# A change to a kernel

A Trainium2 kernel in raw Bass. Each change is traced through the code before it is run; then its result is given, and at the end why.

## The inputs

The reference program's inputs, by name, type and shape:

~~~text
L0_attn_hidden_states: float32 [8, 512, 128]
L0_attn_attention_mask: float32 [4, 128]
L0_attn_rel_embeddings: float32 [64, 128]
L0_attn_Wq: float32 [128, 128]
L0_attn_bq: float32 [128]
L0_attn_Wk: float32 [128, 128]
L0_attn_bk: float32 [128]
L0_attn_Wv: float32 [128, 128]
L0_attn_bv: float32 [128]
L0_attn_Wo: float32 [128, 128]
L0_attn_bo: float32 [128]
L0_attn_ln_scale: float32 [128]
L0_attn_ln_bias: float32 [128]
L0_ffn_weight: float32 [128, 128]
L1_attn_Wz_f: float32 [128, 128]
L1_attn_bz_f: float32 [128]
L1_attn_Wh_f: float32 [128, 128]
L1_attn_bh_f: float32 [128]
L1_attn_Wz_b: float32 [128, 128]
L1_attn_bz_b: float32 [128]
L1_attn_Wh_b: float32 [128, 128]
L1_attn_bh_b: float32 [128]
L1_attn_W_out: float32 [256, 128]
L1_attn_b_out: float32 [128]
L1_ffn_w_router: float32 [128, 8]
L1_ffn_wi: float32 [8, 128, 512]
L1_ffn_wo: float32 [8, 512, 128]
L2_attn_context: float32 [2, 256, 96]
L2_attn_Wq: float32 [128, 1024]
L2_attn_Wk: float32 [96, 1024]
L2_attn_Wv: float32 [96, 1024]
L2_attn_Wout: float32 [1024, 128]
L2_attn_bout: float32 [128]
L2_ffn_W_r: float32 [128, 128]
L2_ffn_W_k: float32 [128, 128]
L2_ffn_W_v: float32 [128, 128]
L2_ffn_mu_r: float32 [128]
L2_ffn_mu_k: float32 [128]
L3_attn_qkv_w: float32 [384, 128]
L3_attn_qkv_b: float32 [384]
L3_attn_kn_g: float32 [8]
L3_attn_kn_b: float32 [8]
L3_attn_vn_g: float32 [8]
L3_attn_vn_b: float32 [8]
L3_attn_temperature: float32 [16, 1, 1]
L3_attn_attn_bias: float32 [16, 8, 8]
L3_attn_p1_w: float32 [128, 128]
L3_attn_p1_b: float32 [128]
L3_attn_p2_w: float32 [128, 128]
L3_attn_p2_b: float32 [128]
L3_ffn_norm_g: float32 [128]
L3_ffn_norm_b: float32 [128]
L3_ffn_slot_g: float32 [128]
L3_ffn_slot_b: float32 [128]
L3_ffn_scale: float32 [1]
L3_ffn_slot_embeds: float32 [16, 64, 128]
L3_ffn_Wg: float32 [16, 128, 256]
L3_ffn_bg: float32 [16, 256]
L3_ffn_Wu: float32 [16, 128, 256]
L3_ffn_bu: float32 [16, 256]
L3_ffn_Wd: float32 [16, 256, 128]
L3_ffn_bd: float32 [16, 128]
~~~

## The kernel

This version passes the check below. Parts that the changes do not touch are left out, as marked.

~~~python
import numpy as np
from contextlib import ExitStack
import concourse.bass as bass
from concourse import mybir
F32 = mybir.dt.float32
F32R = mybir.dt.float32r
BF = mybir.dt.bfloat16
ACT = mybir.ActivationFunctionType
ALU = mybir.AluOpType
AX = mybir.AxisListType
NB, NT, NH = 8, 32, 16
SEQ = 512
NBH = NB * NH
SLOTS = 6
ROW = 4 * 256 + 4 * 192
BACK_D = 960
BACK = BACK_D + 4 * 192
# ... lines 18 to 31 left out
def constants():
    c = {}
    c["ident"] = np.eye(128, dtype=np.float32)
# ... lines 35 to 63 left out
class Engine:
    def __init__(self, handle, own):
        self.e, self.own, self.n, self.seen = handle, own, 0, {}
    def wait_ge(self, sem, value):
        if value > self.seen.get(sem.name, 0):
            self.seen[sem.name] = value
            self.e.wait_ge(sem, value)
# ... lines 71 to 75 left out
class Arena:
    def __init__(self, nc, ar, at):
        self.nc, self.ar, self.at, self.top, self.n = nc, ar, at, 0, 0
# ... lines 79 to 84 left out
    def take(self, *dims, rows=128):
        n = int(np.prod(dims))
        ap = self.ar[0:rows, self.top:self.top + n]
        self.top += -(-n // 8) * 8
        assert self.top <= self.ar.shape[1], self.top
        return self.view(ap, dims)
# ... lines 91 to 144 left out
def program(nc, a, out):
    ctx = ExitStack()
    with ctx:
        def sem(name):
            return ctx.enter_context(nc.semaphore(name))
# ... lines 150 to 156 left out
        ident = sb("ident", [128, 128])
        NMV = sb("NMV", [128, NT, 2])
        ar_at = -(-nc.sbuf_base // 32) * 32
        AR = sb("AR", [128, 40700])
        XNr = nc.alloc_sbuf_tensor_at("XNr", [128, NT, 128], F32R, offset=xn_at)
        XTr = nc.alloc_sbuf_tensor_at("XTr", [128, NT * 128], F32R, offset=xt_at)
        PS = ctx.enter_context(nc.psum_tensor("PS", [128, 8, 512], F32))
        scr = nc.dram_tensor("scr", [SLOTS, 128 * ROW], F32, kind="Internal").ap()
        qsc = nc.dram_tensor("qsc", [2 * QSZ], BF, kind="Internal").ap()
        pgd = nc.dram_tensor("pgd", [128, 3, 256], BF, kind="Internal").ap()
        own = {k: sem("own_" + k) for k in ("pe", "dv", "ac", "po", "sp")}
        ld_id, ld_x, ld_pos = sem("ld_id"), sem("ld_x"), sem("ld_pos")
        ld = [sem(f"ld{k}") for k in range(4)]
        n_v, n_q, n_y, n_xd, n_xp, n_tr, n_xt = (sem("n_" + k) for k in ("v", "q", "y", "xd", "xp", "tr", "xt"))
# ... lines 171 to 175 left out
            if not known:
                stats(dv, mv[:, sl, :], t["st"][:, sl, :], X[:, sl, :])
            dv.settle()
            ts(dv, t["v"][:, sl], mv[:, sl, 1], 1e-5, None, ALU.add).then_inc(n_v, 1)
        def norm_scale(dv, L, t, c, pool, known):
            sl = slice(8 * c, 8 * c + 8)
            mv = NMV if known else t["mv"]
            dv.wait_ge(n_v, 4 * L + c + 1)
            dv.wait_ge(n_q, 4 * L + c + 1)
            newton(dv, t["y"][:, sl], t["v"][:, sl], t["tmp"][:, sl]).then_inc(n_y, 1)
            dv.wait_ge(n_y, 4 * L + c + 1)
            for i in range(8 * c, 8 * c + 8):
                if i % 8 not in pool:
                    ins = ts(dv, XN[:, i, :], X[:, i, :], mv[:, i, 0:1], t["y"][:, i:i + 1], ALU.subtract, ALU.mult)
            ins.then_inc(n_xd, 1)
        def norm_dv(dv, L, t, pool, known):
            for c in range(5):
                if c < 4:
                    norm_stats(dv, L, t, c, known)
                if c:
                    norm_scale(dv, L, t, c - 1, pool, known)
        def norm_po(po, L, t, pool, known):
            mv = NMV if known else t["mv"]
            for c in range(4):
                po.wait_ge(n_y, 4 * L + c + 1)
                for i in range(8 * c, 8 * c + 8):
                    if i % 8 in pool:
                        ts(po, XN[:, i, :], X[:, i, :], mv[:, i, 0:1], t["y"][:, i:i + 1], ALU.subtract, ALU.mult).then_inc(n_xp, 1)
        def norm_root(ac, L, t, c):
            sl = slice(8 * c, 8 * c + 8)
            ac.wait_ge(n_v, 4 * L + c + 1)
            act(ac, t["tmp"][:, sl], t["v"][:, sl], ACT.Sqrt).then_inc(n_q, 1)
        def norm_ac(ac, L, t):
            for c in range(4):
                norm_root(ac, L, t, c)
        def norm_xt1(ac, L, k, bank):
            ac.wait_ge(n_tr, 8 * L + k + 1)
            copy(ac, XT[:, k * 512:k * 512 + 512], PS[:, bank, :]).then_inc(n_xt, 1)
        def norm_xt(ac, L):
            for k in range(8):
                norm_xt1(ac, L, k, k)
        def norm_tr(pe, L, k, pooled, bank):
            pe.wait_ge(n_xd, 4 * L + k // 2 + 1)
            pe.wait_ge(n_xp, pooled)
            for j in range(4):
                ins = pe.e.transpose(PS[:, bank, j * 128:j * 128 + 128], XN[:, 4 * k + j, :], ident[:, :])
            ins.then_inc(n_tr, 1)
        def norm_pe(pe, L, n_pool):
            for k in range(8):
                norm_tr(pe, L, k, n_pool(k // 2), k)
        def tr(pe, out, in_):
            k = in_.shape[0]
            return pe.e.transpose(out, in_, ident[0:k, 0:k])
        A0 = Arena(nc, AR, ar_at)
        ptb = A0.take(5, 4, 512)
        wq, wk, wv, wo, sw = (A0.take(128) for _ in range(5))
        skm = A0.take(2, 2, 64)
        lnsc, lnb, bvt, bot = (A0.take(128) for _ in range(4))
        colb, pat, mask16, far, gdif = A0.take(2), A0.take(3), A0.take(16), A0.take(2), A0.take(1)
        relT, oh, bkt = ptb[:, 0, 0, 0:64], ptb[0:64, 0, 1, 0:258], ptb[0:64, 0, 2, 0:128]
        posk, PGF, PGR = ptb[0:64, 1, 0, 0:128], ptb[:, 1, 1, 0:256], ptb[:, 1, 2, 0:256]
        PGS = ptb[:, 1, 3, 0:384].bitcast(BF).rearrange("p (a s) -> p a s", a=3)
        zero = flat(ptb[:, 2, :, :])
        PGO = A0.take16(2, 16, 128)
        OPN = 3
        OP = [[A0.take16(4, 512) for _ in range(3)] for _ in range(OPN)]
        SEL, SELD = A0.take(2, 16, 4), A0.take(2, 16)
        XF = A0.take(3, 512)
        PARTS = [A0.take16(3, 512) for _ in range(3)]
        VA = [A0.take(4, 16, 9) for _ in range(2)]
        GG = [A0.take(ROW) for _ in range(3)]
        GC = [g[:, 0:1024].rearrange("p (f c) -> p f c", c=256) for g in GG]
        GD = [g[:, 1024:1792].rearrange("p (f c) -> p f c", c=192) for g in GG]
        XNf = XN[:, :, :].rearrange("p a b -> p (a b)")
        CD = [A0.take(BACK), XNf[:, 0:BACK], XNf[:, BACK:2 * BACK]]
        OS = XNf[:, 2 * BACK:2 * BACK + 512]
        G0A = [A0.take(2, 4, 16), XNf[:, 2 * BACK + 512:2 * BACK + 640].rearrange("p (x q h) -> p x q h", x=2, q=4)]
        PBN = 3
        PB = [A0.take(512) for _ in range(PBN)]
        TMP = [A0.take(4, 3, 64) for _ in range(2)]
# ... lines 256 to 261 stand in the diff
        nst4 = A0.take(4, 6)
        lst, lmv, ly, lv, ltmp = A0.take(4, 6), A0.take(4, 2), A0.take(4), A0.take(4), A0.take(4)
        NT0 = dict(st=flat(PB[0].rearrange("p (a b) -> p a b", b=1))[:, 0:192].rearrange("p (a b) -> p a b", b=6),
                   mv=PB[1][:, 0:64].rearrange("p (a b) -> p a b", b=2),
                   y=PB[2][:, 0:32], v=PB[2][:, 64:96], tmp=PB[2][:, 128:160])
# ... lines 267 to 273 stand in the diff
        pv_mm, os_c = sem("l0_pv"), sem("l0_os")
        m_mm, m_ac, m_dv, sp_a, sp_p = (sem("l0_" + k) for k in ("m_mm", "m_ac", "m_dv", "sp_a", "sp_p"))
        tn_v, tn_q, tn_n, t1_ok = (sem("l0_" + k) for k in ("tn_v", "tn_q", "tn_n", "t1"))
        qw = [sem(f"l0_qw{k}") for k in range(2)]
        opl = [sem(f"l0_opl{k}") for k in range(OPN)]
        wr = [sem(f"l0_wr{k}") for k in range(3)]
        rd = [sem(f"l0_rd{k}") for k in range(3)]
        STEPS0 = 4 * NBH + 20
        LAST = [30] * NB + [20]
        def small(u):
            b, r = divmod(u, 64)
            uses = []
            if b + 1 < NB and b < NB:
                uses += [(k, b + 1, 0) for k, at in (("q", 1), ("k", 3), ("far", 5), ("g0", 7), ("v", 20)) if r == at]
            if b < NB and r in (26, 42, 58):
                uses.append(("heads", b, (r - 26) // 16))
            if b >= 1:
                uses += [(k, b - 1, 3 if k == "heads" else 0)
                         for k, at in (("heads", 10), ("ct", 12), ("mo", 14), ("sw", 15)) if r == at]
            return uses
        order = [(k, 0, 0) for k in ("q", "k", "far", "g0", "v")]
        for u in range(STEPS0):
            order += small(u)
        number, emptied, n_ac, n_dv = {}, [], 0, 0
        for i, use in enumerate(order):
            number[use] = i
            if use[0] in ("q", "k", "far", "g0", "ct"):
                n_ac += 1
                emptied.append((m_ac, n_ac))
            else:
                n_dv += 1
                emptied.append((m_dv, n_dv))
        def loaded(en, G):
            en.wait_ge(opl[G % OPN], 96 * (G // OPN + 1))
        def l0_pe(pe):
            pe.wait_ge(ld_id, 16)
            pe.wait_ge(ld_pos, 64)
            mm(pe, PS[0:64, 7, 0:128], relT, wk, True, True).then_inc(set_mm, 1)
            pe.wait_ge(set_dv, 1)
            mm(pe, PS[:, 6, 0:256], posk, oh[:, 0:256], True, True)
            mm(pe, PS[:, 6, 256:258], posk, oh[:, 256:258], True, True).then_inc(set_mm, 1)
            def bank(use):
                i = number[use]
                if i:
                    pe.wait_ge(*emptied[i - 1])
                return PS[:, B_M, :]
            def small_mm(use):
                what, b, g = use
                ps = bank(use)
                if what in ("q", "k"):
                    ins = mm(pe, ps, wq if what == "q" else wk, XT[:, b * SEQ:b * SEQ + SEQ], True, True)
                elif what == "far":
                    pe.wait_ge(*emptied[number["q", b, 0]])
                    pe.wait_ge(*emptied[number["k", b, 0]])
                    pe.wait_ge(sel_ok, 1)
                    mm(pe, ps[0:64, :], SEL[:, 0].rearrange("p a b -> p (a b)"), XF[:, 0, :], True, False)
                    ins = mm(pe, ps[0:64, :], SEL[:, 1].rearrange("p a b -> p (a b)"), XF[:, 1, :], False, True)
                elif what == "g0":
                    pe.wait_ge(*emptied[number["k", b, 0]])
                    for x in range(2):
                        for q in range(4):
                            ins = mm(pe, ps[:, 64 * x + 16 * q:64 * x + 16 * q + 16], XF[:, x, q * 128:q * 128 + 128], SELD[:, x],
                                     True, True)
                elif what == "v":
                    for q in range(4):
                        i = b * 4 + q
                        ins = mm(pe, ps[:, q * 128:q * 128 + 128], XT[:, i * 128:i * 128 + 128], wv, True, True)
                elif what == "heads":
                    pe.wait_ge(os_c, 4 * b + g + 1)
                    for q in range(4):
                        ins = tr(pe, ps[:, q * 128:q * 128 + 128], OS[:, q * 128:q * 128 + 128])
                elif what == "ct":
                    pe.wait_ge(*emptied[number["heads", b, 3]])
                    for q in range(4):
                        ins = tr(pe, ps[:, q * 128:q * 128 + 128], CT[:, q, :, :, :].rearrange("p g h d -> p (g h d)"))
                elif what == "mo":
                    pe.wait_ge(*emptied[number["ct", b, 0]])
                    for q in range(4):
                        i = b * 4 + q
                        mm(pe, ps[:, q * 128:q * 128 + 128], CTT[:, q * 128:q * 128 + 128], wo, True, False)
                        ins = mm(pe, ps[:, q * 128:q * 128 + 128], XT[:, i * 128:i * 128 + 128], ident[:, :], False, True)
                else:
                    pe.wait_ge(sgn, 1)
                    for q in range(4):
                        i = b * 4 + q
                        ins = mm(pe, ps[:, q * 128:q * 128 + 128], XT[:, i * 128:i * 128 + 128], sw, True, True)
                ins.then_inc(m_mm, 1)
            def g_of(n, x):
                G, hh = divmod(n, 4)
                loaded(pe, G)
                pe.wait_ge(g_o, 2 * n + x)
                for q in range(4):
                    ins = mm(pe, PS[:, B_G, q * 128:q * 128 + 128], OP[G % OPN][x][:, hh, q * 128:q * 128 + 128],
                             PGO[:, x, n % 16, :], True, True)
                ins.then_inc(g_mm, 1)
            def scores(v):
                n, ib = divmod(v, 4)
# ... lines 371 to 392 stand in the diff
                T = PS[:, 3 + v % 2, :]
                pe.wait_ge(s_ex, v + 1)
                if v >= 2:
                    pe.wait_ge(to_a, v - 1)
                for jb in range(4):
                    ins = tr(pe, T[:, jb * 128:jb * 128 + 128], PB[v % PBN][:, jb * 128:jb * 128 + 128])
                ins.then_inc(t_mm, 1)
            def pv(G, jb):
                b, g = divmod(G, 4)
                OB = PS[:, B_PV, :]
                if jb == 0:
                    pe.wait_ge(to_a, 16 * G + 16)
                    pe.wait_ge(*emptied[number["v", b, 0]])
                    if G:
                        pe.wait_ge(os_c, G)
                for hh in range(4):
                    ins = mm(pe, OB[32 * hh:32 * hh + 9, :], VA[b % 2][:, jb, g * 4 + hh, :], ptb[:, (4 * G + hh) % 5, jb, :],
                             jb == 0, jb == 3)
                if jb == 3:
                    ins.then_inc(pv_mm, 1)
            norm_tr(pe, 0, 0, 1, 0)
            norm_tr(pe, 0, 1, 1, 1)
            pe.wait_ge(ld[0], 12 * 16)
            pe.wait_ge(set_dv, 4)
            pe.wait_ge(n_xt, 1)
            for what in ("q", "k", "far", "g0", "v"):
                small_mm((what, 0, 0))
            for k in range(2, 8):
                if k >= 4:
                    pe.wait_ge(n_xt, k - 3)
                norm_tr(pe, 0, k, k // 2 + 1, k % 4)
            pe.wait_ge(pg_r, 12 * 16)
            pe.wait_ge(dv_init, GG_0)
            for n in range(4):
                g_of(n, 0)
                g_of(n, 1)
            pe.wait_ge(n_xt, 8)
            for u in range(STEPS0):
                n, ib = divmod(u, 4)
                for use in small(u):
                    small_mm(use)
                if ib in (0, 2) and n + 4 < NBH:
                    g_of(n + 4, ib // 2)
                if n < NBH:
                    scores(u)
                G, r = divmod(u - 21, 16)
                if 0 <= G < 4 * NB and r < 4:
                    pv(G, r)
                if 0 <= u - 4 < 4 * NBH:
                    p_tr(u - 4)
        def l0_dv(dv):
            dv.e.memset(zero, 0.0).then_inc(dv_init, 1)
            dv.wait_ge(ld_pos, 64)
            dv.wait_ge(set_mm, 1)
            tt(dv, posk, PS[0:64, 7, 0:128], bkt, ALU.add).then_inc(set_dv, 1)
            for k in range(3):
                dv.e.memset(GG[k], 0.0).then_inc(dv_init, 1)
            dv.wait_ge(set_mm, 2)
            dv.e.tensor_copy(PGF[:, 0:128], PS[:, 6, 0:128]).then_inc(set_dv, 1)
            ts(dv, PGF[:, 128:256], PS[:, 6, 128:256], SC, None, ALU.mult).then_inc(set_dv, 1)
            dv.e.tensor_copy(far, PS[:, 6, 256:258]).then_inc(set_dv, 1)
            dv.wait_ge(set_ac, 1)
            dv.wait_ge(set_dv, 4)
            tt(dv, PGR, PGF, PGS[:, 0], ALU.subtract).then_inc(set_dv, 1)
            dv.e.memset(PS[:, B_PV, :], 0.0).then_inc(dv_init, 1)
            dv.wait_ge(ld_x, 16)
            norm_stats(dv, 0, NT0, 0, False)
            dv.wait_ge(set_dv, 5)
            dv.wait_ge(set_ac, 2)
            tt(dv, PGS[:, 2], PGR, PGS[:, 1], ALU.subtract).then_inc(set_dv, 1)
            dv.wait_ge(ld[0], 12 * 16)
            ts(dv, colb[:, 0:1], colb[:, 0:1], SC, None, ALU.mult).then_inc(set_dv, 1)
            norm_scale(dv, 0, NT0, 0, (7,), False)
            norm_stats(dv, 0, NT0, 1, False)
            dv.step(dv.e.memset(SEL, 0.0))
            dv.settle()
            for x in range(2):
                for y in range(2):
                    dv.step(ts(dv, SEL[:, x, :, 2 * x + y], mask16, far[:, y:y + 1], None, ALU.mult))
            dv.step(tt(dv, gdif, far[:, 0:1], far[:, 1:2], ALU.subtract))
            dv.settle()
            dv.step(ts(dv, SEL[:, 1], SEL[:, 1], SC, None, ALU.mult))
            dv.step(ts(dv, SELD[:, 0], mask16, gdif, None, ALU.mult))
            dv.settle()
            ts(dv, SELD[:, 1], SELD[:, 0], SC, None, ALU.mult).then_inc(sel_ok, 1)
            def pattern(k):
                dv.wait_ge(dv_init, PT_0)
                for x in range(3):
                    ts(dv, flat(OP[k][x]), zero, pat[:, x:x + 1], None, ALU.add).then_inc(op_init, 1)
            norm_scale(dv, 0, NT0, 1, (7,), False)
            norm_stats(dv, 0, NT0, 2, False)
            pattern(0)
            norm_scale(dv, 0, NT0, 2, (7,), False)
            norm_stats(dv, 0, NT0, 3, False)
            pattern(1)
            norm_scale(dv, 0, NT0, 3, (7,), False)
            pattern(2)
            def v_out(b):
                dv.wait_ge(m_mm, number["v", b, 0] + 1)
                dv.wait_ge(po_init, VA_0)
                if b >= 2:
                    dv.wait_ge(pv_mm, 4 * (b - 1))
                tt(dv, VA[b % 2][:, :, :, 0:8], PS[:, B_M, :].rearrange("p (q h d) -> p q h d", q=4, h=16),
                   bc(bvt.rearrange("p (h d) -> p h d", h=16).unsqueeze(1), [128, 4, 16, 8]), ALU.add).then_inc(m_dv, 1)
            def g_out(n, x):
                dv.wait_ge(g_mm, 2 * n + x + 1)
                dv.wait_ge(p_cr, 3 * n + 1)
                dv.wait_ge(dv_init, GG_0)
                if n >= 3:
                    dv.wait_ge(wr[n % 3], 16 * (n // 3))
                dst = GC[n % 3][:, :, 64:192] if x == 0 else GD[n % 3][:, :, 0:128]
                step = TMP[n % 2][:, :, x:x + 2, :].rearrange("p f a c -> p f (a c)")
                tt(dv, dst, quarters(PS[:, B_G, :]), step, ALU.add).then_inc(g_o, 1)
            def add(v):
                n, ib = divmod(v, 4)
                S = PS[:, v % 3, :]
                lo, hi = max(0, 128 * ib - 64), min(512, 128 * ib + 192)
                o = 64 - 128 * ib
                dv.wait_ge(s_mm, v + 1)
                dv.wait_ge(rd[n % 3], 16 * (n // 3 + 1))
                tt(dv, S[:, lo:hi], S[:, lo:hi], CD[n % 3][:, 256 * ib + lo + o:256 * ib + hi + o], ALU.add).then_inc(s_ad, 1)
                dv.wait_ge(s_ad, v + 1)
                if v >= 8:
                    dv.wait_ge(s_ex, v - 7)
                minus_max(dv, MX[:, v % 8:v % 8 + 1], S).then_inc(s_mx, 1)
            def heads_out(b, g):
                ps = PS[:, B_M, :].rearrange("p (q h r) -> p q h r", q=4, h=4)
                dv.wait_ge(m_mm, number["heads", b, g] + 1)
                dv.settle()
                dv.step(dv.e.reciprocal(RD, ps[:, :, :, 8]))
                dv.settle()
                if b and g == 0:
                    dv.wait_ge(m_mm, number["ct", b - 1, 0] + 1)
# ... lines 526 to 554 left out
            for u in range(STEPS0 + 1):
                n, ib = divmod(u, 4)
                b, r = divmod(u, 64)
                if 0 <= u - 1 < 4 * NBH:
                    add(u - 1)
                if ib in (1, 3) and n + 4 < NBH:
                    g_out(n + 4, ib // 2)
# ... lines 562 to 570 left out
        def l0_ac(ac):
# ... lines 572 to 586 left out
                elif what == "far":
                    copy(ac, XF[0:64, 2, :], ps[0:64, :]).then_inc(m_ac, 1)
                else:
                    act(ac, XF[:, k, :], ps, ACT.Identity, bias=colb[:, k:k + 1], scale=1.0 if k else SC).then_inc(m_ac, 1)
            def split_ac(b, k, half):
                n = 64 if k == 2 else 128
                P, x, tmp = PARTS[k][0:n], XF[0:n, k, :], XR[0:n]
                if half == 0:
                    ac.wait_ge(*emptied[number[("q", "k", "far")[k], b, 0]])
                    if b:
                        ac.wait_ge(qw[(b - 1) % 2], 208 * ((b - 1) // 2 + 1))
                    copy(ac, P[:, 0], x).then_inc(sp_a, 1)
                else:
                    ac.wait_ge(sp_p, 6 * b + 2 * k + 1)
                    copy(ac, P[:, 1], tmp).then_inc(sp_a, 1)
            def exp(v):
                ac.wait_ge(s_mx, v + 1)
                if v >= PBN:
                    ac.wait_ge(t_mm, v - PBN + 1)
                act(ac, PB[v % PBN], PS[:, v % 3, :], ACT.Exp, bias=MX[:, v % 8:v % 8 + 1]).then_inc(s_ex, 1)
            def p_out(v):
                n, ib = divmod(v, 4)
                ac.wait_ge(t_mm, v + 1)
                if n >= 5:
                    ac.wait_ge(pv_mm, (n - 5) // 4 + 1)
                copy(ac, ptb[:, n % 5, :, ib * 128:ib * 128 + 128], quarters(PS[:, 3 + v % 2, :])).then_inc(to_a, 1)
            def os_out(G):
                ac.wait_ge(pv_mm, G + 1)
                if G:
                    ac.wait_ge(m_mm, number["heads", (G - 1) // 4, (G - 1) % 4] + 1)
                copy(ac, OS, PS[:, B_PV, :]).then_inc(os_c, 1)
            def ct_out(b):
                ac.wait_ge(m_mm, number["ct", b, 0] + 1)
                ac.wait_ge(t1_ok, b)
                copy(ac, CTT, PS[:, B_M, :]).then_inc(m_ac, 1)
            xf_out("q", 0)
            xf_out("k", 0)
            split_ac(0, 0, 0)
            norm_root(ac, 0, NT0, 1)
            xf_out("far", 0)
            split_ac(0, 0, 1)
            xf_out("g0", 0)
            split_ac(0, 1, 0)
            norm_root(ac, 0, NT0, 2)
            norm_xt1(ac, 0, 1, 1)
            norm_xt1(ac, 0, 2, 2)
            norm_xt1(ac, 0, 3, 3)
            split_ac(0, 1, 1)
            norm_root(ac, 0, NT0, 3)
            split_ac(0, 2, 0)
            norm_xt1(ac, 0, 4, 0)
            norm_xt1(ac, 0, 5, 1)
            split_ac(0, 2, 1)
            norm_xt1(ac, 0, 6, 2)
            norm_xt1(ac, 0, 7, 3)
            act(ac, sw, sw, ACT.Sign).then_inc(sgn, 1)
            for u in range(STEPS0 + 1):
                n, ib = divmod(u, 4)
                b, r = divmod(u, 64)
                if 0 <= u - 2 < 4 * NBH:
                    exp(u - 2)
                if 0 <= u - 5 < 4 * NBH:
                    p_out(u - 5)
                if b + 1 < NB and b < NB:
                    if r in (2, 4, 6, 8):
                        xf_out(("q", "k", "far", "g0")[r // 2 - 1], b + 1)
                    if r in (7, 10, 13, 16, 19, 22):
                        split_ac(b + 1, (r - 7) // 6, (r - 7) // 3 % 2)
                G, k = divmod(u - 25, 16)
                if k == 0 and 0 <= G < 4 * NB:
                    os_out(G)
                if b >= 1:
                    if r == 13:
                        ct_out(b - 1)
                    if r == 17:
                        ac.wait_ge(tn_v, b)
                        act(ac, ltmp, lv, ACT.Sqrt).then_inc(tn_q, 1)
        def l0_po(po):
            po.e.memset(PGO, 0.0).then_inc(po_init, 1)
            for k in range(2):
# ... lines 667 to 672 stand in the diff
                po.wait_ge(sp_a, 6 * b + 2 * k + 1 + half)
                po.wait_ge(sp_p, 6 * b + 2 * k + half)
                if half == 0:
                    tt(po, tmp, x, P[:, 0], ALU.subtract).then_inc(sp_p, 1)
                else:
                    tt(po, P[:, 2], tmp, P[:, 1], ALU.subtract).then_inc(sp_p, 1)
            def corr(n):
                b, h = divmod(n, 16)
                step = G0A[b % 2][:, :, :, h:h + 1]
                po.wait_ge(*emptied[number["g0", b, 0]])
                if n >= 2:
                    po.wait_ge(g_o, 2 * (n - 1))
                band = TMP[n % 2][:, :, 0::2, :].rearrange("p f x c -> p x f c")
                tt(po, band, bc(skm[:, 0].unsqueeze(2), [128, 2, 4, 64]), bc(step, [128, 2, 4, 64]), ALU.mult).then_inc(p_cr, 1)
            def beside(n):
                step = G0A[n // 16 % 2][:, :, :, n % 16:n % 16 + 1]
                if n >= 3:
                    po.wait_ge(wr[n % 3], 16 * (n // 3))
                for x, dst in ((0, GC[n % 3][:, :, 0:64]), (1, GD[n % 3][:, :, 128:192])):
                    tt(po, dst, bc(skm[:, 1, x].unsqueeze(1), [128, 4, 64]), bc(step[:, x], [128, 4, 64]), ALU.mult).then_inc(p_cr, 1)
            def tail(b):
                xs = slice(b * 4, b * 4 + 4)
                po.wait_ge(tn_n, b + 1)
                po.step(tt(po, T1, T1, bc(lnsc.unsqueeze(1), [128, 4, 128]), ALU.mult))
                po.settle()
                po.step(tt(po, T1, T1, bc(lnb.unsqueeze(1), [128, 4, 128]), ALU.add))
                po.settle()
                po.wait_ge(*emptied[number["sw", b, 0]])
                tt(po, X[:, xs, :], X[:, xs, :], T1, ALU.add).then_inc(t1_ok, 1)
            def norm7(c):
                po.wait_ge(n_y, c + 1)
                i = 8 * c + 7
                ts(po, XN[:, i, :], X[:, i, :], NT0["mv"][:, i, 0:1], NT0["y"][:, i:i + 1], ALU.subtract, ALU.mult).then_inc(n_xp, 1)
            norm7(0)
            for k in range(3):
                split(0, k, 0)
                norm7(k + 1)
                split(0, k, 1)
            po.wait_ge(ld[0], 12 * 16)
            po.wait_ge(po_init, TMP_0)
            po.wait_ge(dv_init, GG_0)
            for n in range(5):
                corr(n)
                beside(n)
            for u in range(STEPS0 + 1):
                n, ib = divmod(u, 4)
                b, r = divmod(u, 64)
                if ib == 1 and n + 5 < NBH:
                    corr(n + 5)
                if ib == 3 and n + 5 < NBH:
                    beside(n + 5)
                if b + 1 < NB and b < NB and r in (8, 11, 14, 17, 20, 23):
                    split(b + 1, (r - 8) // 6, (r - 8) // 3 % 2)
                if b >= 1 and r == LAST[b] - 4 + 3 * (b == NB):
                    tail(b - 1)
        def l0_sp(sp):
            sp.wait_ge(set_dv, 6)
            sp.wait_ge(set_ac, 2)
            sp.e.dma_start(pgd, PGS).then_inc(pg_w, 16)
            sp.wait_ge(pg_w, 16)
            sp.wait_ge(po_init, PGO_0)
            for k, parts in enumerate(((0, 1, 2, 0, 1, 0), (0, 0, 0, 1, 1, 2))):
                for x, part in enumerate(parts):
                    src = bass.AP(pgd.tensor, part * 256 + k * 128, [[768, 8], [8 * 768, 16], [1, 128]])
                    sp.e.dma_start(PGO[8 * x:8 * x + 8, k], src).then_inc(pg_r, 16)
            def q_write(b, k):
                base = b % 2 * QSZ + k * 16 * 48 * 512
                sp.wait_ge(sp_p, 6 * b + 2 * k + 2)
                sp.wait_ge(sp_a, 6 * b + 2 * k + 2)
                if b >= 2:
                    loaded(sp, 4 * (b - 2) + 2)
                    loaded(sp, 4 * (b - 2) + 3)
                if k == 2:
                    sp.e.dma_start(bass.AP(qsc.tensor, base, [[1536, 64], [1, 1536]]),
                                   flat(PARTS[2][0:64])).then_inc(qw[b % 2], 16)
                    return
                for x, part in enumerate((0, 0, 0, 1, 1, 2) if k == 0 else (0, 1, 2, 0, 1, 0)):
                    sp.e.dma_start(bass.AP(qsc.tensor, base + x * 8 * 512, [[48 * 512, 16], [512, 8], [1, 512]]),
                                   PARTS[k][:, part, :]).then_inc(qw[b % 2], 16)
            def load_group(G):
                b, g = divmod(G, 4)
                o, base, done = OP[G % OPN], b % 2 * QSZ, opl[G % OPN]
                rows = lambda k: bass.AP(qsc.tensor, base + (k * 16 + 4 * g) * 48 * 512, [[512, 48], [48 * 512, 4], [1, 512]])
# ... lines 756 to 760 left out
                sp.e.dma_start(o[0][0:48], rows(0)).then_inc(done, 16)
                sp.e.dma_start(o[0][48:54], bass.AP(qsc.tensor, far_, [[512, 6], [6144, 4], [1, 512]])).then_inc(done, 16)
                for x in (1, 2):
                    sp.e.dma_start(o[x][0:48], rows(1)).then_inc(done, 16)
                    sp.e.dma_start(o[x][54:57], bass.AP(qsc.tensor, far_ + (1 + x) * 1536, [[512, 3], [6144, 4], [1, 512]])
                                   ).then_inc(done, 16)
            def write(n):
                sp.wait_ge(g_o, 2 * n + 2)
                sp.wait_ge(p_cr, 3 * n + 3)
                if n >= SLOTS:
                    sp.wait_ge(rd[(n - SLOTS) % 3], 16 * ((n - SLOTS) // 3 + 1))
                sp.e.dma_start(bass.AP(scr.tensor, n % SLOTS * 128 * ROW, [[ROW, 128], [1, ROW]]), GG[n % 3]).then_inc(wr[n % 3], 16)
            def read(n):
# ... lines 774 to 779 left out
                sp.e.dma_start(CD[n % 3], src).then_inc(rd[n % 3], 16)
# ... lines 781 to 790 left out
            for u in range(4 * NBH):
                n, ib = divmod(u, 4)
# ... lines 793 to 795 left out
                if u % 16 == 2 and u // 16 + 2 < NBH // 4:
                    load_group(u // 16 + 2)
                if ib == 1 and n + 2 < NBH:
                    read(n + 2)
                if ib == 3 and n + 4 < NBH:
                    write(n + 4)
        def after_l0(en):
            en.wait_ge(s_mm, 4 * NBH)
# ... lines 804 to 809 left out
            en.wait_ge(p_cr, 3 * NBH)
# ... lines 811 to 826 left out
        HT = [A1.take(4, 512) for _ in range(2)]
# ... lines 828 to 832 left out
        on_po, cx_dv, u_mm, a_ac, g_dv, gz_po, sc_dv, bo_po, so_mm, so_dv = (
            sem("l1_" + k) for k in ("ones", "c1x", "u_mm", "sig", "g_dv", "gz_po", "scan", "bout", "so_mm", "so_dv"))
        rt_mm, rt_dv, rt_ac = (sem("l1_rt_" + k) for k in ("mm", "dv", "ac"))
        xh_ac, xl_po, d_dv, di_mm, xin_ac = (sem("l1_" + k) for k in ("xh", "xl", "d", "di_mm", "xin"))
        up_mm, ge_ac, dn_mm, eo_dv = (sem("l1_" + k) for k in ("up_mm", "gelu", "dn_mm", "eo"))
        cd_dv, cd_po, ct_mm, cc_ac, cm_mm, cx1_dv = (sem("l1_" + k) for k in ("cd_dv", "cd_po", "ct_mm", "cc", "cm_mm", "cx"))
# ... lines 839 to 843 left out
        def l1_pe(pe):
# ... lines 845 to 901 left out
            def down(e):
                pv_ = PS[:, 4 + e % 2 * 2:6 + e % 2 * 2, :].rearrange("p k (g c) -> p (k g) c", c=128)
                rows, H = slice(64 * (e % 2), 64 * (e % 2) + 64), HT[e % 2]
# ... lines 905 to 907 left out
                for g, f in [(g + x, f) for g in range(4) for f in range(4) for x in (0, 4)]:
                    ins = mm(pe, pv_[rows, g, :], H[:, f, g * 64:g * 64 + 64], wo2[:, e, f, :], f == 0, f == 3)
# ... lines 910 to 945 left out
        def l1_dv(dv):
# ... lines 947 to 1002 left out
            def scan(u):
                rv = slice(None, None, -1) if u % 2 else slice(None)
                H = H_[u % 4]
# ... lines 1006 to 1031 left out
            for e in range(8):
                rows = slice(64 * (e % 2), 64 * (e % 2) + 64)
                pv_ = PS[:, 4 + e % 2 * 2:6 + e % 2 * 2, :].rearrange("p k (g c) -> p (k g) c", c=128)
                dv.wait_ge(dn_mm, e + 1)
                dv.e.tensor_copy(EO1[rows, e // 2, :, :], pv_[rows, :, :]).then_inc(eo_dv, 1)
# ... lines 1037 to 1049 left out
        def l1_ac(ac):
# ... lines 1051 to 1056 left out
            for u in range(16):
                d = u % 2
                p0, p1 = PS[:, 2 * u % 4, :], PS[:, (2 * u + 1) % 4, :]
# ... lines 1060 to 1063 left out
                act(ac, A_[u % 3], p0, ACT.Sigmoid, bias=c1x[:, 2 * d:2 * d + 1], scale=-1.0).then_inc(a_ac, 1)
                act(ac, Z_[u % 3], p0, ACT.Sigmoid, bias=c1[:, 2 * d:2 * d + 1]).then_inc(a_ac, 1)
                ac.wait_ge(u_mm, 2 * u + 2)
                act(ac, G_[u % 3], p1, ACT.Sigmoid, bias=c1[:, 2 * d + 1:2 * d + 2]).then_inc(a_ac, 1)
# ... lines 1068 to 1126 left out
        ctxT = A2.take(512, rows=96)
        wkT, wvT, wqT, wout2 = A2.take(8, 96), A2.take(8, 96), A2.take(8, 128), A2.take(8, 128)
        GU = [A2.take(1024, rows=96) for _ in range(2)]
# ... lines 1130 to 1139 left out
        gu_mm, gu_ac, mv_mm, mv_ac, mv_dv, mu_dv, xh2_ac, xl2_dv = (
            sem("l2_" + k) for k in ("gu_mm", "gu_ac", "mv_mm", "mv_hi", "mv_lo", "mu", "xh", "xl"))
        s2_mm, s2_mx, s2_ex, s2_rc, nd_dv, nd_po, t2_mm, hi2_ac, lo2_dv, pv2_mm, oc2_ac = (
            sem("l2_" + k) for k in ("s_mm", "s_mx", "s_ex", "s_rc", "nd_dv", "nd_po", "t_mm", "hi", "lo", "pv", "oc"))
        mi_mm, mi_dv, fz_po, fx_ac, fx_dv, fk_po, fr_ac, fo_po = (
            sem("l2_" + k) for k in ("mi_mm", "mi_dv", "fz", "fx_ac", "fx_dv", "fk", "fr", "fo"))
# ... lines 1146 to 1154 left out
        def l2_pe(pe):
# ... lines 1156 to 1185 left out
            def p_tr(v):
                T = PS[:, 3 + v % 2, :]
                pe.wait_ge(*normed(v))
                if v >= 2:
                    pe.wait_ge(lo2_dv, v - 1)
                for jb in range(4):
                    ins = tr(pe, T[:, jb * 128:jb * 128 + 128], PB2[v % 4][:, jb * 128:jb * 128 + 128])
                ins.then_inc(t2_mm, 1)
# ... lines 1194 to 1223 left out
            for u in range(STEPS2):
                if 0 <= u - 5 < NV2:
                    p_tr(u - 5)
# ... lines 1227 to 1234 left out
        def l2_dv(dv):
# ... lines 1236 to 1280 left out
            def lo(v):
# ... lines 1282 to 1297 left out
            for u in range(STEPS2 + 2):
# ... lines 1299 to 1301 left out
                if 0 <= u - 7 < NV2:
                    lo(u - 7)
# ... lines 1304 to 1322 left out
        def l2_ac(ac):
# ... lines 1324 to 1347 left out
            def hi(v):
# ... lines 1349 to 1359 left out
            for u in range(STEPS2):
# ... lines 1361 to 1363 left out
                if 0 <= u - 6 < NV2:
                    hi(u - 6)
# ... lines 1366 to 1457 left out
        f_pe, f_dv, f_ac, f_po = (sem("l3_front_" + k) for k in ("pe", "dv", "ac", "po"))
        s3_mm, s3_mx, s3_ex, s3_rc, nd3_dv, nd3_po, t3_mm, hi3_ac, lo3_dv, pv3_mm, so3_ac = (
            sem("l3_" + k) for k in ("s_mm", "s_mx", "s_ex", "s_rc", "nd_dv", "nd_po", "t_mm", "hi", "lo", "pv", "slots"))
        wg_ld, wd_ld = [sem(f"l3_wg{k}") for k in range(3)], [sem(f"l3_wd{k}") for k in range(3)]
        pr_ac, pr_po, up3_mm, ge3_ac, gg_dv, dn3_mm, eo3_dv, eh_ac, el_po = (
            sem("l3_" + k) for k in ("pr_ac", "pr_po", "up", "gelu", "gg", "dn", "eo", "eh", "el"))
        c_mj, c_ot, c_dn, c_tr, c_x = (sem("l3_c_" + k) for k in ("mj", "ot", "dn", "tr", "x"))
        o_st = sem("out_st")
        F_PE = {0: "q", 1: "kv0", 2: "kv1", 14: "km", 17: "kq", 19: "p1", 21: "p2", 28: "tr"}
        F_DV = {2: "kv0", 3: "kv1", 4: "s1", 8: "v1", 10: "vn", 15: "km", 18: "ta", 22: "x2", 23: "nv", 25: "xn", 30: "lo"}
        F_AC = {1: "qt", 7: "sq", 9: "root", 20: "gelu", 24: "root2", 29: "hi", 30: "xnh"}
        F_PO = {0: "x1", 5: "vs", 11: "gb", 26: "ngb", 31: "lo"}
# ... lines 1470 to 1479 left out
        def f_empty(en, use):
            what, b = use
            if what in ("q", "p1"):
                en.wait_ge(f_ac, cnt_ac["qt" if what == "q" else "gelu", b])
            else:
                en.wait_ge(f_dv, cnt_dv[{"kv0": "kv0", "kv1": "kv1", "km": "km", "kq": "ta", "p2": "x2", "tr": "lo",
# ... lines 1486 to 1491 left out
        def l3_pe(pe):
# ... lines 1493 to 1495 left out
            def front(what, b):
# ... lines 1497 to 1515 left out
                elif what == "p1":
# ... lines 1517 to 1531 left out
            def scores(v):
                b, p = divmod(v, 8)
                sl, sp_ = slice(b * SEQ, b * SEQ + SEQ), slice(p * 128, p * 128 + 128)
                pe.wait_ge(f_dv, max(cnt_dv["lo", b], cnt_dv["slo1", 0]))
                pe.wait_ge(f_ac, max(cnt_ac["hi", b], cnt_ac["shi1", 0]))
# ... lines 1537 to 1539 left out
            def p_tr(v):
                T = PS[:, 2 + v % 2, :]
                if v % 4 == 1:
                    pe.wait_ge(nd3_po, v // 4 + 1)
                else:
                    pe.wait_ge(nd3_dv, v - (v + 2) // 4 + 1)
                if v >= 2:
                    pe.wait_ge(lo3_dv, v - 1)
                for jb in range(4):
                    ins = tr(pe, T[:, jb * 128:jb * 128 + 128], PB3[v % 4][:, jb * 128:jb * 128 + 128])
                ins.then_inc(t3_mm, 1)
            def pv(g, j):
# ... lines 1552 to 1554 left out
                if j == 0:
# ... lines 1556 to 1558 left out
                    pe.wait_ge(f_po, cnt_po["lo", b])
# ... lines 1560 to 1564 left out
            for u in range(STEPS3):
                v = u - LEAD
                if 0 <= v - 5 < NV3:
                    p_tr(v - 5)
# ... lines 1569 to 1575 left out
        def l3_dv(dv):
# ... lines 1577 to 1583 left out
            def front(what, b):
# ... lines 1585 to 1641 left out
                elif what == "lo":
                    sl = slice(b * SEQ, b * SEQ + SEQ)
                    dv.wait_ge(f_ac, cnt_ac["hi", b])
# ... lines 1645 to 1675 left out
            def lo(v):
# ... lines 1677 to 1691 left out
            for u in range(STEPS3):
                v = u - LEAD
                if 0 <= v - 7 < NV3:
                    lo(v - 7)
# ... lines 1696 to 1703 left out
        def l3_ac(ac):
# ... lines 1705 to 1709 left out
            def front(what, b):
# ... lines 1711 to 1724 left out
                elif what == "gelu":
                    ac.wait_ge(f_pe, cnt_pe["p1", b])
                    if b + 1 < NB:
                        ac.wait_ge(f_dv, cnt_dv["v1", b + 1])
                    ins = act(ac, HG, PS[:, f_bank["p1", b], :], ACT.Gelu, bias=cols3[:, 1:2])
# ... lines 1730 to 1732 left out
                elif what == "hi":
# ... lines 1734 to 1746 left out
            def hi(v):
# ... lines 1748 to 1758 left out
            for u in range(STEPS3):
                v = u - LEAD
                if 0 <= v - 6 < NV3:
                    hi(v - 6)
# ... lines 1763 to 1826 left out
        def ex_pe(pe):
            def up(e):
                H = HV[e % 2]
# ... lines 1830 to 1839 left out
            def down(e):
                rows = slice(64 * (e % 2), 64 * (e % 2) + 64)
# ... lines 1842 to 1846 left out
                for g, f in [(g + x, f) for g in range(4) for f in range(2) for x in (0, 4)]:
                    ins = mm(pe, pv_[rows, g, :], GB[e % 2][:, f, g * 64:g * 64 + 64], WD[e % 3][:, f, :], f == 0, f == 1)
# ... lines 1849 to 1854 left out
        def ex_dv(dv):
            dv.wait_ge(ld[3], NL3 + 16)
            def eo(e):
                rows = slice(64 * (e % 2), 64 * (e % 2) + 64)
                pv_ = PS[:, 4 + e % 2 * 2:6 + e % 2 * 2, :].rearrange("p k (g c) -> p (k g) c", c=128)
                dv.wait_ge(dn3_mm, e + 1)
                tt(dv, EO[rows, e // 2, :, :], pv_[rows, :, :], bc(bd[rows, e // 2, :].unsqueeze(1), [64, 8, 128]),
# ... lines 1862 to 1871 left out
        def ex_ac(ac):
            def prep(e):
                H = HV[e % 2]
# ... lines 1875 to 1895 left out
        def ex_po(po):
            def prep(e):
                H = HV[e % 2]
# ... lines 1899 to 1919 left out
        def co_pe(pe):
# ... lines 1921 to 1926 left out
            def p_tr(v):
                T = PS[:, 4 + v % 2, :]
                pe.wait_ge(s3_ex, NV3 + v + 1)
                if v >= 2:
                    pe.wait_ge(lo3_dv, NV3 + v - 1)
                for jb in range(4):
                    ins = tr(pe, T[:, jb * 128:jb * 128 + 128], PBC[v % 3][:, jb * 128:jb * 128 + 128])
                ins.then_inc(t3_mm, 1)
# ... lines 1935 to 1947 left out
            for u in range(NVC + 13):
                if 0 <= u - 4 < NVC:
                    p_tr(u - 4)
# ... lines 1951 to 1961 left out
        def co_dv(dv):
# ... lines 1963 to 1974 left out
            def lo(v):
# ... lines 1976 to 1995 left out
            for u in range(NVC + 13):
                if 0 <= u - 6 < NVC:
                    lo(u - 6)
# ... lines 1999 to 2006 left out
        def co_ac(ac):
# ... lines 2008 to 2013 left out
            def hi(v):
# ... lines 2015 to 2020 left out
            for u in range(NVC + 13):
                if 0 <= u - 5 < NVC:
                    hi(u - 5)
# ... lines 2024 to 2085 left out
        def run_sp(g):
            sp = Engine(g, own["sp"])
            sp.e.dma_start(ident[:, :], a["ident"]).then_inc(ld_id, 16)
# ... lines 2089 to 2173 left out
~~~

## The check

Each version is built for the chip and then run in the instruction-level simulator with its race detector on. The run must end, and the outputs must be finite and agree with the reference within bounds. A version can fail by a data race, a semaphore race, a deadlock, NaN or inf, wrong values, a read of memory that it has not written, or a refusal by the build. The simulator fills memory that was never written with NaN and refuses most reads of bytes that still belong to an earlier tile.

## Change 1, to the kernel above

~~~diff
--- before.py
+++ after.py
@@ -256,6 +256,7 @@
         CT = A0.take(4, 4, 4, 8)
         RD = A0.take(4, 4)
         MX = A0.take(8)
+        Z64 = A0.take(64, rows=64)
         T1 = A0.take(4, 128)
         XR = A0.take(512)
         CTT = flat(T1)
@@ -267,7 +268,7 @@
         B_PV, B_G, B_M = 5, 6, 7
         dv_init, po_init, op_init = sem("dv_init"), sem("po_init"), sem("op_init")
         PT_0, GG_0 = 1, 5
-        PGO_0, VA_0, TMP_0 = 1, 3, 5
+        PGO_0, VA_0, TMP_0, Z_0 = 1, 3, 5, 6
         sgn, set_mm, set_dv, set_ac, sel_ok, pg_w, pg_r = (sem("set_" + k) for k in ("sgn", "mm", "dv", "ac", "sel", "pgw", "pgr"))
         s_mm, s_ad, s_mx, s_ex, t_mm, to_a = (sem("l0_" + k) for k in ("s_mm", "s_ad", "s_mx", "s_ex", "t_mm", "to_a"))
         g_mm, g_o, p_cr = (sem("l0_" + k) for k in ("g_mm", "g_o", "p_cr"))
@@ -371,22 +372,30 @@
                 G, hh = divmod(n, 4)
                 OQ, OL, OU = OP[G % OPN]
                 S = PS[:, v % 3, :]
-                DB = lambda jb, lo, hi: CD[n % 3][:, BACK_D + 192 * jb + lo:BACK_D + 192 * jb + hi]
+                DB = lambda jb, lo, hi, p0=0, p1=128: CD[n % 3][p0:p1, BACK_D + 192 * jb + lo:BACK_D + 192 * jb + hi]
                 loaded(pe, G)
                 if v >= 3:
                     pe.wait_ge(s_ex, v - 2)
                 pe.wait_ge(rd[n % 3], 16 * (n // 3 + 1))
                 q = OQ[:, hh, ib * 128:ib * 128 + 128]
-                pe.e.matmul(S[:, 128 * ib:128 * ib + 128], DB(ib, 64, 192), ident[:, :], start=True, stop=True, is_transpose=True)
+                if ib < 3:
+                    jb = ib + 1
+                    band(S[:, 128 * jb:128 * jb + 64], DB(jb, -64, 64, 0, 64), ident[0:64, 0:64], True)
+                    if ib == 0:
+                        pe.wait_ge(po_init, Z_0)
+                        band(S[0:64, 0:64], Z64, ident[0:64, 0:64], True)
+                else:
+                    band(S[:, 384:512], DB(3, 64, 192), ident[:, :], True)
                 if ib:
                     jb = ib - 1
-                    add(S[0:64, 128 * jb + 64:128 * jb + 128], DB(jb, 192, 256), ident[:, 64:128], False)
+                    band(S[0:64, 128 * jb + 64:128 * jb + 128], DB(jb, 192, 256, 64, 128), ident[64:128, 64:128], ib < 3)
                 if ib < 3:
-                    jb = ib + 1
-                    add(S[64:128, 128 * jb:128 * jb + 64], DB(jb, 0, 64), ident[:, 0:64], False)
+                    band(S[:, 128 * ib:128 * ib + 128], DB(ib, 64, 192), ident[:, :], False)
                 if ib:
                     add(S[:, 0:128 * ib], q, OL[:, hh, 0:128 * ib], True)
                 add(S[:, 128 * ib:512], q, OU[:, hh, 128 * ib:512], True).then_inc(s_mm, 1)
+            def band(out, lhsT, rhs, start):
+                pe.e.matmul(out, lhsT, rhs, start=start, stop=start, is_transpose=True, skip_group_check=True)
             def add(out, lhsT, rhs, stop):
                 return pe.e.matmul(out, lhsT, rhs, start=False, stop=stop, skip_group_check=True)
             def p_tr(v):
@@ -667,6 +676,7 @@
                 po.e.memset(VA[k], 1.0).then_inc(po_init, 1)
             for k in range(2):
                 po.e.memset(TMP[k], 0.0).then_inc(po_init, 1)
+            po.e.memset(Z64, 0.0).then_inc(po_init, 1)
             def split(b, k, half):
                 n = 64 if k == 2 else 128
                 P, x, tmp = PARTS[k][0:n], XF[0:n, k, :], XR[0:n]
~~~

### Trace

**Step 1. The hunks.**
- Hunk 1 adds `Z64 = A0.take(64, rows=64)` between `MX` and `T1`. It moves `T1`, `XR`, `CTT` and later takes up by 64 words.
- Hunk 2 adds the threshold `Z_0 = 6` on `po_init`.
- Hunk 3 gives `DB` a partition range. It replaces one full transpose and two K=128 matmuls by `band` transposes, in a new order with new start flags, into bank `v % 3`. It adds a PE wait on `po_init`.
- Hunk 4 adds a Pool memset of `Z64` with an increment of `po_init`.

**Step 2. Space.** The arena words run as follows.
- `ptb` takes 10240, five weights 640, `skm` 256, four vectors 512 and the small constants 48, giving 11696.
- `PGO` takes 2048 (13744), `OP` 9216 (22960), `SEL` and `SELD` 160 (23120), `XF` 1536 (24656) and `PARTS` 2304 (26960).
- `VA` takes 1152 (28112), `GG` 5376 (33488), `CD[0]` 1728 (35216), `G0A[0]` 128 (35344), `PB` 1536 (36880) and `TMP` 1536 (38416).
- `CT`, `RD` and `MX` take 536 (38952), `Z64` 64 (39016), and `T1` and `XR` 1024 (40040). The small tail takes 80.

The end is 40120 words, 160480 bytes, against 40700 words, 162800 bytes. The assertion in `take` holds.

**Step 3. Who writes `Z64` before the PE reads it?** The Pool increments are PGO 1, VA 2 and 3, TMP 4 and 5, Z64 6. At v=0 the PE executes `pe.wait_ge(po_init, Z_0)` with value 6, which needs all six completions. `Engine.wait_ge` drops only later waits already satisfied. The memset precedes `split` and has no wait of its own, so no cycle forms. Older waits at 1, 3 and 5 keep their producers. Nothing printed rewrites `Z64` during the phase, and `after_l0` waits for all `s_mm`. The later arenas' full layout and other waits are left out.

**Step 4. Operands.**
- For ib<3, the first band has lhsT `[64 partitions, 128]`, rhs `ident[0:64,0:64]` and out `[128,64]`. These are the shapes of in.T @ identity.
- For jb=1 it reads CD columns 960+192-64=1088 to 1216. For jb=3 it reads 1472 to 1600, below BACK=1728.
- The left-corner band uses partitions 64..127 for both lhsT and rhs. `ident[64:128,64:128]` is a true 64×64 identity. Out is `[64,64]`.
- `Z64` is 64×64 with the matching identity.
- All operands are fp32, in and out, starting at partition 0 or 64. The wait on `rd[n % 3]` stands before all of them, and that DMA fills the whole `CD[n % 3]`.

**Step 5. Do the old corner values survive?** The old right corner was `out[64+m, c] = DB(jb)[c, m]`, c<64. The new band gives `out[m', c] = DB(jb)[c, m'-64]`, identical for m'=64..127. The old left corner picked partitions 64..127 through `ident[:, 64:128]`, and the new one reads exactly those partitions. Both match.

**Step 6. What lands in rows 0..63 of the first band?** Those rows take columns 128..191 of block jb-1, partitions 0..63. That data belongs to the diagonal block and cannot be assumed zero. It lands in S[0:64, 128jb:128jb+64], which formerly got nothing before the score matmul. If its written bits stayed set, `add(... OU ...)` would add to it and the scores would be wrong. The bits decide.

**Step 7. ib=0, by hand.**
- Band A has start=True over 128 partitions. It clears the bank in all four quadrants, then sets columns 128..191.
- The Z64 band has start=True on rows 0..63. The Trainium skill's PSUM page says such a start clears the 2 KiB bank only over the quadrants written, so quadrants 0 and 1 are cleared over all 512 columns. The unwanted block becomes bit-clear, and rows 64..127 keep the wanted corner.
- The diagonal transpose has start=False. Rows 0..63, columns 0..63 hold 0 with the bit set, so 0+x=x, and an overwrite would give x too. Elsewhere in the block the bits are clear and x is written.
- OU covers 0..511. It accumulates on the diagonal and on rows 64..127 of columns 128..191, and overwrites the unwanted block.

The result is right.

**Step 8. ib=1 and ib=2.** At ib=1, A writes columns 256..319. The left corner then writes S[0:64, 64:128] with `start = ib < 3`, True, which clears rows 0..63 of the bank and leaves the corner set. The diagonal writes 128..255 on clear bits. OL over 0..127 adds on the corner and overwrites the rest. OU over 128..511 overwrites rows 0..63 of 256..319 and adds on rows 64..127. At ib=2 the numbers move to 384..447, S[0:64, 192:256] and 256..383, with the same outcome.

**Step 9. ib=3.** The diagonal at 384..511 has start=True over all partitions. The left corner S[0:64, 320:384] has start=False on clear bits, so it overwrites and sets. OL over 0..383 and OU over 384..511 then finish as before.

**Step 10. Could a start clear all partitions and lose the right corner?** Unchanged `pv` starts four groups at partitions 0, 32, 64 and 96 of one bank at jb=0, then accumulates at jb=1. That needs per-quadrant clearing, and that version passes. The PSUM page also states that an fp32 transpose sets its bits, which OL and OU need. The `start=False` transposes depend on bits only where Z64 put zero.

**Step 11. Row tiles.** At ib=1 and 2, A runs on array rows 0..63 and the left corner on rows 64..127, adjacent and into one bank with no wait between. Is that a collision? The Trainium skill's PSUM page warns that different row tiles must not access one bank at the same time, and reports the measured error for row tiles of one tiling mode. Here A is 64 rows by 128 columns and the corner 64 by 64, so the column extents differ. The measured case does not cover that pair if that makes two tiling modes, and whether the two overlap is then unsettled by the page. Matmuls start and complete in program order, and their columns are disjoint, so values do not depend on it. The doubt stays open as a possible bank conflict. At ib=0 both sit on row tile 0; at ib=3 the first band spans all 128 rows.

**Step 12. Bank reuse and consumers.** The `s_ex` wait at v-2 still precedes every write to bank `v % 3`, and `s_mm` is still on the last OU matmul, so DVE's `add` sees the finished bank. `band` is defined before `scores` is called, and the `band` in `corr` is another scope.

**Step 13. Weighing.** Values, bits, space and semaphores close. The riskiest new access is the nonzero block in rows 0..63 of the first band, closed by the Z64 or corner band with start=True ahead of OU. The residual risk is a row-tile conflict report at v=1. The forecast is a pass, with a data race as the runner-up.

Verdict before the run: it passes the check (chance of passing: 69 in 100).

### Result

The version failed with a data race.

~~~text
PsumBankConflict: PSUM bank conflict (core 0): PE WRITE(PS) and the earlier PE WRITE(PS) both use PSUM bank 1, partitions 0-31, and nothing orders them: the earlier instruction is PE instruction #93 and engine PE is only synchronized with PE instructions through #83. PSUM collision: two Tensor Engine matmuls from different row tiles (stationary operands at SBUF partitions 0 and 64, tiling mode 64x128) write the same PSUM bank quadrant (partitions 0-127 and 0-63) without ordering. The PE array runs different row tiles of one tiling mode concurrently; on trn2 this is NRT error 1004 (PSUM_COLLISION) at 4 or more fp32 columns per matmul and silently wrong sums at 1-2 columns.
Prior Instruction I-222 :  PE Matmult out=[dt.float32@PS_set+768:[[4096, 128], [1, 64]]] in=[dt.float32@ident_set:[[128, 64], [1, 64]], dt.float32@AR_set+34768:[[40700, 64], [1, 128]]] start_tensor_calc=True stop_tensor_calc=True is_transpose=True tile_size=(64, 128) tile_position=(0, 0) 
Current Instruction I-223 :  PE Matmult out=[dt.float32@PS_set+576:[[4096, 64], [1, 64]]] in=[dt.float32@ident_set+8256:[[128, 64], [1, 64]], dt.float32@AR_set+2639440:[[40700, 64], [1, 64]]] start_tensor_calc=True stop_tensor_calc=True is_transpose=True tile_size=(64, 64) tile_position=(64, 0) 
~~~

## Trying a fix

Step 11 left this open: I-222 is the ib=1 right-corner `band` (row tile 0, 64x128), I-223 the left-corner `band` (row tile 64, 64x64), both into bank 1. The left corner must leave row tile 64, yet keep its start on rows 0..63.

~~~diff
--- before.py
+++ after.py
@@ -389,5 +389,6 @@
                 if ib:
                     jb = ib - 1
-                    band(S[0:64, 128 * jb + 64:128 * jb + 128], DB(jb, 192, 256, 64, 128), ident[64:128, 64:128], ib < 3)
+                    pe.e.matmul(S[0:64, 128 * jb + 64:128 * jb + 128], DB(jb, 192, 256), ident[:, 64:128],
+                                start=ib < 3, stop=ib < 3, skip_group_check=True)
                 if ib < 3:
                     band(S[:, 128 * ib:128 * ib + 128], DB(ib, 64, 192), ident[:, :], False)
~~~

The left corner again contracts over 128 partitions, so no stationary operand starts at partition 64. Its output still covers rows 0..63, so `start=ib < 3` clears the unwanted block as before. The selector `ident[:, 64:128]` gave right values in the passing kernel. The risk is that mixing a 64-row transpose with a 128-row matmul is refused, but the v=0 diagonal already followed such a transpose. Space and counts do not change, so a pass is likely. Chance of passing: 86 in 100.

The patched version passed the check.

The run confirms that the left corner's row tile was the fault, though not how a chip behaves, since the patched version was not run on one. "The left corner must leave row tile 64" is too strong: a completion wait between the two bands would also order them. The patch cures the fault without added order. It gives up the left corner's half-height transpose; the right corner, the diagonal and `Z64` keep the change.

## Why change 1 failed

The rule is AWS's, quoted on the Trainium skill's PSUM page: different row tiles must not access one bank at the same time, and software must order them. Before the change, all these stationary operands spanned 128 partitions. A chip is at risk: the page measured the error at four or more columns, and these write 64. That measurement is worded for one tiling mode, and the printed message puts both matmuls in one, 64x128.

The trace in hindsight. Step 11 found the exact pair and then discounted it: "The measured case does not cover that pair". It took the different column extent as leaving the pair unsettled, though the message gives one tiling mode, 64x128, for both. The AWS sentence on the PSUM page forbids different row tiles in one bank without that qualification. The diff shows lhsT partitions 0..63, then 64..127, one bank and no `wait_ge` between, which was enough before the run to treat the pair as a likely conflict.

Step 11 also says "values do not depend on it" because matmuls complete in program order. Order of starts and ends does not separate two concurrent tiles, and the page reports error 1004 or silently wrong sums for such writes. Step 13 then ranked the open conflict below a pass.

The patched version returns the left corner to `DB(jb, 192, 256)` with `ident[:, 64:128]`, but keeps `start=ib < 3`. It passes, which bears out the clearing argument of step 8 apart from the row tiles.

The last sentence of step 10 is the wrong way round. By the written-bits rule that step 7 uses, the bits do not matter where `Z64` put zero, since adding and overwriting give the same value there; a `start=False` transpose needs clear bits wherever it must overwrite old data. Steps 7 to 9 show that they are clear, so no value goes wrong there.

The space sum of step 2 is borne out as far as `CD[0]`: its base of 33488 gives the printed AR offset 34768.

To carry over. When a matmul is cut to part of the contraction partitions, compare the start partitions of its stationary operand with those of every matmul that no wait separates from it. If two are different row tiles of one tiling mode writing one PSUM bank and quadrant, even in disjoint columns, put a completion wait or an explicit drain between them, give them different banks, put them on one row tile, or keep one of them at full height.
